# A change to a kernel

A Trainium2 kernel in raw Bass. Each change is traced through the code before it is run; then its result is given, and at the end why.

## The inputs

From the reference program:

~~~python
kernel_name = 'mk_seq_postln_d2_jaxref_r8_61ea13'
~~~

The reference program's inputs, by name, type and shape:

~~~text
L0_attn_x: float32 [1, 2048, 128]
L0_attn_Wq: float32 [128, 128]
L0_attn_bq: float32 [128]
L0_attn_Wk: float32 [128, 32]
L0_attn_bk: float32 [32]
L0_attn_Wv: float32 [128, 32]
L0_attn_bv: float32 [32]
L0_attn_Wo: float32 [128, 128]
L0_attn_bo: float32 [128]
L0_ffn_w1: float32 [128, 512]
L0_ffn_b1: float32 [512]
L0_ffn_w2: float32 [512, 128]
L0_ffn_b2: float32 [128]
L1_attn_Wq: float32 [128, 128]
L1_attn_Wk: float32 [128, 128]
L1_attn_Wv: float32 [128, 128]
L1_attn_Wo: float32 [128, 128]
L1_attn_bo: float32 [128]
L1_ffn_w1_w: float32 [512, 128]
L1_ffn_w1_s: float32 [512]
L1_ffn_w2_w: float32 [512, 128]
L1_ffn_w2_s: float32 [512]
L1_ffn_h1_w: float32 [512, 512]
L1_ffn_h1_s: float32 [512]
L1_ffn_h2_w: float32 [512, 512]
L1_ffn_h2_s: float32 [512]
L1_ffn_w3_w: float32 [128, 512]
L1_ffn_w3_s: float32 [128]
~~~

## The kernel

This version passes the check below. Parts that the changes do not touch are left out, as marked.

~~~python
from contextlib import ExitStack
import concourse.bass as bass
from concourse import mybir
F32 = mybir.dt.float32
BF16 = mybir.dt.bfloat16
ALU = mybir.AluOpType
ACT = mybir.ActivationFunctionType
AX_X = mybir.AxisListType.X
T = 2048
D = 128
H = 16
HD = D // H
P = 128
CH = 512
NC = T // CH
TPC = CH // P
NT = T // P
QUADS = H // 4
HID = 512
KH = HID // P
ROWS = 64
MROW = 6 * HD
NROW = MROW + 3
Q_PARTS = (0, 0, 1, 0, 2, 1)
K_PARTS = (0, 1, 0, 2, 0, 1)
SCALE = float(HD) ** -0.5
EPS = 1e-5
FIRST = ["Wq", "Wqs", "Wk", "Wks", "Wv", "ident"]
FIRST_W = [D, D, D, D, D, P]
VEC = ["bq", "bqs", "bk", "bks"]
REST = ["mask_ts", "mask_st", "Wo", "W1", "W2", "Wq1", "Wk1", "Wv1", "Wo1", "A", "B", "H1", "H2", "W3"]
REST_W = [P, P, D, HID, KH * D, D, D, D, D, HID, HID, KH * HID, KH * HID, KH * D]
COLS = ["b1", "sa", "sb", "s1", "s2"]
def offsets():
    at, off = 0, {}
    for n, w in list(zip(FIRST, FIRST_W)) + [(n, 1) for n in VEC]:
        off[n] = (at, w)
        at += w
    first = at
    for n, w in list(zip(REST, REST_W)) + [(n, KH) for n in COLS]:
        off[n] = (at, w)
        at += w
    return off, first, at
OFF, FIRST_END, PACK_W = offsets()
ROWV = ["bv", "bo", "b2", "bo1", "s3"]
def groups(c):
    full = [[(2 * k, 0, 0), (2 * k + 1, 0, CH)] for k in range(2 * c)]
    wide = [(4 * c, 0, 0), (4 * c + 1, P, CH), (4 * c + 3, 3 * P, CH + 3 * P)]
    narrow = [(4 * c + 2, 2 * P, 0)]
    return full + ([narrow, wide] if c else [wide, narrow])
GROUPS = [groups(c) for c in range(NC)]
STEPS = [len(g) for g in GROUPS]
STEP0 = [sum(STEPS[:c]) for c in range(NC)]
NSTEP = sum(STEPS)
MAXB = [4 * TPC * (c + 1) for c in range(NC)]
MAX0 = [sum(MAXB[:c]) for c in range(NC)]
NMAX = sum(MAXB)
def step_width(tiles):
    return max(col + CH - t0 for _, t0, col in tiles)
MLP1 = [("gate", 0), ("gate", 1), ("h1", 0), ("h1", 1), ("h2", 0), ("h2", 1), ("out", 0), ("gate", 2), ("out", 1),
        ("gate", 3), ("h1", 2), ("h1", 3), ("h2", 2), ("h2", 3), ("out", 2), ("out", 3)]
def mlp1_index(kind, c):
    before = MLP1[:MLP1.index((kind, c))]
    return KH * NC + KH * len([k for k, _ in before if k != "out"])
def program(nc, x_in, xT_in, pack, rows, cos, sin, out):
    with ExitStack() as ctx:
        def sb(name, shape, dt=F32):
            return ctx.enter_context(nc.sbuf_tensor(name, shape, dt))
        def psum(name, shape):
            return ctx.enter_context(nc.psum_tensor(name, shape, F32))
        def sem(name):
            return ctx.enter_context(nc.semaphore(name))
        q_all = nc.dram_tensor("q_all", (H, ROWS, T), BF16).ap()
        k_all = nc.dram_tensor("k_all", (H, ROWS, T), BF16).ap()
        q_quad = q_all.rearrange("(g a h) r t -> g (h r) a t", g=QUADS, a=2)
        k_quad = k_all.rearrange("(g a h) r t -> g (h r) a t", g=QUADS, a=2)
        W = sb("W", [P, PACK_W])
        R = sb("R", [P, len(ROWV), D])
        X = sb("X", [P, NT, D])
        XB = sb("XB", [P, NT, D])
        XT = sb("XT", [P, T])
        ident16 = sb("ident16", [P, P], BF16)
        mask_ts = sb("mask_ts", [P, P], BF16)
        mask_st = sb("mask_st", [P, P], BF16)
        ones = sb("ones", [P, 2 * T], BF16)
        Qn = sb("Qn", [P, 2, CH], BF16)
        Kn = sb("Kn", [P, 2, CH], BF16)
        Qr = sb("Qr", [P, 2, T], BF16)
        Kr = sb("Kr", [P, 2, T], BF16)
        V = sb("V", [P, NT, H, HD])
        Vq = sb("Vq", [P, NT, 4, 32])
        work = sb("work", [P, 8 * 1024])
        probs = work[:, :].rearrange("p (s n) -> p s n", s=8)
        hid = work[:, :].rearrange("p (s k n) -> p s k n", s=4, k=KH)
        O = sb("O", [P, QUADS, T])
        flat = O[:, :, :].rearrange("p g t -> p (g t)")
        uq = flat[:, 0:CH]
        uk = flat[:, CH:2 * CH]
# ... lines 99 to 114 left out
        Y = sb("Y", [P, 2, TPC, D])
# ... lines 116 to 120 left out
        ST = psum("ST", [P, 2, 1024])
        MX = psum("MX", [P, 2, 512])
        OT = psum("OT", [P, 512])
        MT = psum("MT", [P, 512])
        half = [ST[:, b // 2, 512 * (b % 2):512 * (b % 2) + 512] for b in range(4)]
        def w(name, k=0, n=None):
            at, width = OFF[name]
            n = width if n is None else n
            return W[:, at + k * n:at + (k + 1) * n]
        def row(name):
            return R[:, ROWV.index(name), :]
# ... lines 132 to 136 left out
        s_cst = sem("s_cst")
        s_c16 = sem("s_c16")
        s_ones = sem("s_ones")
# ... lines 140 to 154 left out
        s_n = sem("s_n")
        s_kr = [sem(f"s_kr{k}") for k in range(NC)]
        s_qr = [sem(f"s_qr{k}") for k in range(NC)]
# ... lines 158 to 162 left out
        s_mtp = sem("s_mtp")
        s_mrow = sem("s_mrow")
        s_mq = [sem("s_mq0"), sem("s_mq1")]
        s_st = sem("s_st")
        s_exp = sem("s_exp")
        s_pv = sem("s_pv")
        s_oe = sem("s_oe")
        s_turn = sem("s_turn")
        s_rden = sem("s_rden")
# ... lines 172 to 192 left out
        def q_src(c):
            return (Qn, 0) if c == 0 else (Qr, c * CH)
        @block.sync
        def _(sp):
            sp.dma_start(W[:, 0:FIRST_END], pack[:, 0:FIRST_END]).then_inc(s_w1, 16)
            sp.dma_start(XT[:, :], xT_in).then_inc(s_w1, 16)
            sp.dma_start(X[:, :, :], x_in[0].rearrange("(n p) d -> p n d", p=P)).then_inc(s_x, 16)
            sp.dma_start(W[:, FIRST_END:], pack[:, FIRST_END:]).then_inc(s_rest, 16)
            sp.wait_ge(s_cst, 2)
            for dst in (q_all, k_all):
                sp.dma_start(dst[:, MROW:ROWS, :], ones[:, :]).then_inc(s_ones, 16)
            def store_parts(L):
                for c in range(NC):
                    n = NC * L + c
                    for done, parts, which, dst, landed in ((s_q3, q_parts, Q_PARTS, q_all, s_qst),
                                                            (s_k3, k_parts, K_PARTS, k_all, s_kst)):
                        sp.wait_ge(done, n + 1)
                        for term, part in enumerate(which):
                            sp.dma_start(dst[:, HD * term:HD * (term + 1), c * CH:(c + 1) * CH],
                                         parts[n % 2][:, part, :]).then_inc(landed[n % 2], 16)
            def load_first(g):
                for dst, src in ((Qn, q_quad), (Kn, k_quad)):
                    sp.dma_start(dst[:, :, :], src[bass.ds(g, 1), :, :, 0:CH].rearrange("g p a t -> (g p) a t"))\
                      .then_inc(s_n, 16)
            def load_chunk(dst, src, g, k, landed):
                sp.dma_start(dst[:, :, k * CH:(k + 1) * CH],
                             src[bass.ds(g, 1), :, :, k * CH:(k + 1) * CH].rearrange("g p a t -> (g p) a t"))\
                  .then_inc(landed[k], 16)
            def place_max(L, g, c):
                G = QUADS * L + g
                sp.wait_ge(s_mrow, NC * G + c + 1)
                dst, at = q_src(c)
                for j in range(4):
                    p0 = ROWS * (j % 2) + MROW
                    sp.dma_start(dst[p0:p0 + 3, j // 2, at:at + CH], mrow[3 * j:3 * j + 3, c % 2, :])\
                      .then_inc(s_mq[c % 2], 16)
            def quad(L, g, last):
                G = QUADS * L + g
                place_max(L, g, 1)
                if not last:
                    sp.wait_ge(s_st, 4 * (NSTEP * G + STEP0[1]))
                    load_first(g + 1)
                place_max(L, g, 2)
                if not last:
                    sp.wait_ge(s_st, 4 * (NSTEP * G + STEP0[2]))
                    load_chunk(Qr, q_quad, g + 1, 1, s_qr)
                place_max(L, g, 3)
                if not last:
                    sp.wait_ge(s_st, 4 * (NSTEP * G + STEP0[3]))
                    load_chunk(Qr, q_quad, g + 1, 2, s_qr)
                    for k in range(2):
                        sp.wait_ge(s_st, 4 * (NSTEP * G + STEP0[3] + 2 * k + 2))
                        load_chunk(Kr, k_quad, g + 1, k, s_kr)
                    place_max(L, g + 1, 0)
                    for k in range(2, NC):
                        sp.wait_ge(s_st, 4 * (NSTEP * G + STEP0[3] + 2 * k + 2))
                        load_chunk(Kr, k_quad, g + 1, k, s_kr)
                    load_chunk(Qr, q_quad, g + 1, 3, s_qr)
            for L in range(2):
                store_parts(L)
                if L == 0:
                    sp.wait_ge(s_ones, 32)
                for landed in s_qst + s_kst:
                    sp.wait_ge(landed, 16 * 6 * 2 * (L + 1))
                load_first(0)
                for k in range(NC):
                    load_chunk(Kr, k_quad, 0, k, s_kr)
                    if k:
                        load_chunk(Qr, q_quad, 0, k, s_qr)
                place_max(L, 0, 0)
                with sp.Fori(0, QUADS - 1) as g:
                    quad(L, g, False)
                quad(L, QUADS - 1, True)
            o_view = out[0].rearrange("(n p) d -> p n d", p=P)
            for c in range(NC):
                sp.wait_ge(s_ln, 3 * NC + c + 1)
                sp.dma_start(o_view[:, TPC * c:TPC * (c + 1), :], X[:, TPC * c:TPC * (c + 1), :]).then_inc(s_out, 16)
            sp.wait_ge(s_out, 16 * NC)
        @block.gpsimd
        def _(pool):
            pool.memset(ones[:, :], 1.0).then_inc(s_cst, 1)
            pool.memset(mhalf[:, :], -0.5).then_inc(s_cst, 1)
            pool.memset(Vq[:, :, :, :], 0.0).then_inc(s_cst, 1)
            pool.wait_ge(s_cst, 3)
            pool.memset(Vq[:, :, :, HD:HD + 1], 1.0).then_inc(s_cst, 1)
            pool.dma_start(R[:, :, :].rearrange("p a b -> p (a b)"), rows.partition_broadcast(P)).then_inc(s_rows, 16)
            def add_bias(phase, name):
                for c in range(NC):
                    if phase:
                        pool.wait_ge(s_ln, NC * (phase - 1) + c + 1)
                    for i in range(TPC * c, TPC * (c + 1)):
                        ins = pool.tensor_tensor(XB[:, i, :], X[:, i, :], row(name), ALU.add)
                    ins.then_inc(s_xb, 1)
            def split_keys(L):
                for c in range(NC):
                    n = NC * L + c
                    pool.wait_ge(s_k1, n + 1)
                    pool.wait_ge(s_uk, n + 1)
                    pool.tensor_tensor(rk, uk, k_parts[n % 2][:, 0, :], ALU.subtract).then_inc(s_rk, 1)
                    pool.wait_ge(s_k2, n + 1)
                    pool.wait_ge(s_rk, n + 1)
                    pool.tensor_tensor(k_parts[n % 2][:, 2, :], rk, k_parts[n % 2][:, 1, :], ALU.subtract)\
                        .then_inc(s_k3, 1)
            def take_values(L, g, k):
                pool.tensor_copy(Vq[:, TPC * k:TPC * (k + 1), :, 0:HD],
                                 V[:, TPC * k:TPC * (k + 1), bass.ds(4 * g, 4), :]).then_inc(s_vq, 1)
            def attention(L):
                for k in range(NC):
                    pool.wait_ge(s_took, NC * L + k + 1)
                    take_values(L, 0, k)
                with pool.Fori(0, QUADS - 1) as g:
                    for k in range(NC):
                        pool.wait_ge(s_pv, NSTEP * (QUADS * L + g) + STEP0[3] + 2 * k + 2)
                        take_values(L, g + 1, k)
            def powers(phase):
                for c in range(NC):
                    n = NC * phase + c
                    pool.wait_ge(s_mv, n + 1)
                    pool.tensor_scalar(veps[:, n % 2, :], mean_var[:, n % 2, :, 1], EPS, None, ALU.add).then_inc(s_ve, 1)
                    pool.wait_ge(s_ve, n + 1)
                    pool.tensor_tensor(rstd[:, n % 2, :], veps[:, n % 2, :], mhalf[:, :], ALU.pow).then_inc(s_rs, 1)
            split_keys(0)
            pool.wait_ge(s_x, 16)
            pool.wait_ge(s_rows, 16)
            add_bias(0, "bo")
            attention(0)
            powers(0)
            add_bias(1, "b2")
            powers(1)
            add_bias(2, "bo1")
            split_keys(1)
            attention(1)
            powers(2)
            powers(3)
        @block.tensor
        def _(pe):
            def project(L):
                for c in range(NC):
                    n = NC * L + c
                    xt = XT[:, c * CH:(c + 1) * CH]
                    if L == 0:
                        if c == 0:
                            pe.wait_ge(s_w1, 32)
                    else:
                        pe.wait_ge(s_xt, NC + c + 1)
                    if c == 0 and L:
                        pe.wait_ge(s_hr, KH * NC)
                    if n:
                        pe.wait_ge(s_uq, n)
                    if L:
                        pe.matmul(half[0], w("Wq1"), xt, start=True, stop=True).then_inc(s_proj, 1)
                    else:
                        pe.matmul(half[0], w("Wq"), xt, start=True, stop=True)
                        pe.matmul(half[1], w("Wqs"), xt, start=True, stop=True).then_inc(s_proj, 1)
                    if n:
                        pe.wait_ge(s_uk, n)
                    if L:
                        pe.matmul(half[2], w("Wk1"), xt, start=True, stop=True).then_inc(s_proj, 1)
                    else:
                        pe.matmul(half[2], w("Wk"), xt, start=True, stop=True)
                        pe.matmul(half[3], w("Wks"), xt, start=True, stop=True).then_inc(s_proj, 1)
                    if n:
                        pe.wait_ge(s_took, n)
                    if L and c == 0:
                        pe.wait_ge(s_yr, 2 * NC)
                    for i in range(TPC):
                        mm = pe.matmul(MX[:, 0, i * P:(i + 1) * P], XT[:, c * CH + i * P:c * CH + (i + 1) * P],
                                       w("Wv1" if L else "Wv"), start=True, stop=True)
                    mm.then_inc(s_proj, 1)
            def max_block(L, g, c, b):
                n = NMAX * (QUADS * L + g) + MAX0[c] + b
                j, i, k = b % 4, (b // 4) % TPC, b // (4 * TPC)
                p0 = ROWS * (j % 2)
                Q, at = q_src(c)
                K = Kr if c else Kn
                if b == 0:
                    if c:
                        pe.wait_ge(s_qr[c], 16 * (QUADS * L + g + 1))
                        for kk in range(c + 1):
                            pe.wait_ge(s_kr[kk], 16 * (QUADS * L + g + 1))
                    else:
                        pe.wait_ge(s_n, 32 * (QUADS * L + g + 1))
                if not (c == 0 and b < 2 and L == 0 and isinstance(g, int) and g == 0):
                    pe.wait_ge(s_red, n - 1)
                diag = k == c
                width = (i + 1) * P if diag else CH
                mm = pe.matmul(MX[:, b % 2, 0:width], Q[p0:p0 + MROW, j // 2, at + i * P:at + (i + 1) * P],
                               K[p0:p0 + MROW, j // 2, k * CH:k * CH + width], start=True, stop=not diag)
                if diag:
                    mm = pe.matmul(MX[:, b % 2, i * P:(i + 1) * P], ident16[:, :], mask_ts[:, :], start=False,
                                   stop=True)
                mm.then_inc(s_max, 1)
            def max_rows(L, g, c):
                n = NC * (QUADS * L + g) + c
                pe.wait_ge(s_nmax, n + 1)
                pe.wait_ge(s_mrow, n)
                for i in range(TPC):
                    mm = pe.matmul(MT[0:12, i * P:(i + 1) * P],
                                   nmax[:, c % 2, 4 * i:4 * i + 4, :].rearrange("p j k -> p (j k)"), ident16[:, :],
                                   start=True, stop=True)
                mm.then_inc(s_mtp, 1)
            def scores(L, g, c, s, j):
                u = STEP0[c] + s
                idx = 4 * (NSTEP * (QUADS * L + g) + u) + j
                p0 = ROWS * (j % 2)
                Q, at = q_src(c)
                K = Kr if c else Kn
                if s == 0 and j == 0:
                    pe.wait_ge(s_mq[c % 2], 64 * (2 * (QUADS * L + g) + c // 2 + 1))
                if u or j >= 2:
                    pe.wait_ge(s_exp, idx - 1)
                for tile, t0, col in GROUPS[c][s]:
                    diag = tile >= TPC * c
                    dst = ST[:, j % 2, col:col + CH - t0]
                    mm = pe.matmul(dst, K[p0:p0 + NROW, j // 2, tile * P:(tile + 1) * P],
                                   Q[p0:p0 + NROW, j // 2, at + t0:at + CH], start=True, stop=not diag)
                    if diag:
                        mm = pe.matmul(ST[:, j % 2, col:col + P], ident16[:, :], mask_st[:, :], start=False, stop=True)
                mm.then_inc(s_st, 1)
            def sums(L, g, c, s):
                G = QUADS * L + g
                u = STEP0[c] + s
                if s == 0:
                    pe.wait_ge(s_oe, NC * G + c)
                    pe.wait_ge(s_vq, NC * G + c + 1)
                pe.wait_ge(s_exp, 4 * (NSTEP * G + u + 1))
                for tile, t0, col in GROUPS[c][s]:
                    for j in range(4):
                        lastmm = pe.matmul(OT[32 * j:32 * j + 32, t0:CH], Vq[:, tile, j, :],
                                           probs[:, 4 * (u % 2) + j, col:col + CH - t0],
                                           start=(tile == 0), stop=(s == STEPS[c] - 1 and tile == GROUPS[c][s][-1][0]),
                                           skip_group_check=True)
                lastmm.then_inc(s_pv, 1)
            def quad(L, g, last):
                before = None
                for c in range(NC):
                    if c < NC - 1:
                        ahead = (g, c + 1)
                    else:
                        ahead = None if last else (g + 1, 0)
                    nb = MAXB[ahead[1]] if ahead else 0
                    lots = STEPS[c] - 1
                    done = 0
                    for s in range(STEPS[c]):
                        scores(L, g, c, s, 0)
                        scores(L, g, c, s, 1)
                        if before:
                            sums(L, *before)
                        if ahead and s == STEPS[c] - 1:
                            max_rows(L, *ahead)
                        upto = nb * (s + 1) // lots if s < lots else nb
                        mid = (done + upto) // 2
                        for b in range(done, mid):
                            max_block(L, *ahead, b)
                        scores(L, g, c, s, 2)
                        for b in range(mid, upto):
                            max_block(L, *ahead, b)
                        scores(L, g, c, s, 3)
                        done = upto
                        before = (g, c, s)
                sums(L, *before)
            def turned_sums(L):
                pe.wait_ge(s_oe, NC * QUADS * (L + 1))
                pe.wait_ge(s_exp, 4 * NSTEP * QUADS * (L + 1))
                pe.wait_ge(s_red, NMAX * QUADS * (L + 1))
                for step in range(NT + 2):
                    if step < NT:
                        n = NT * L + step
                        if n >= 2:
                            pe.wait_ge(s_attn, n - 1)
                        for g in range(QUADS):
                            mm = pe.transpose(half[n % 2][:, g * P:(g + 1) * P], O[:, g, step * P:(step + 1) * P],
                                              w("ident"))
                        mm.then_inc(s_turn, 1)
                    if 1 <= step <= NT:
                        n = NT * L + step - 1
                        pe.wait_ge(s_attn, n + 1)
                        if n >= 2:
                            pe.wait_ge(s_ate, n - 1)
                        pe.transpose(half[2 + n % 2][:, 0:P], attn[:, n % 2, :], w("ident")).then_inc(s_atp, 1)
                    if step >= 2:
                        tile = step - 2
                        n = NT * L + tile
                        c, i = divmod(tile, TPC)
                        ln = 2 * NC * L + c
                        pe.wait_ge(s_ate, n + 1)
                        if i == 0 and ln >= 2:
                            pe.wait_ge(s_yr, ln - 1)
                        pe.matmul(MX[:, c % 2, i * P:(i + 1) * P], attnT[:, n % 2, :], w("Wo1" if L else "Wo"),
                                  start=True, stop=True).then_inc(s_wo, 1)
                    if step >= 9 and (step - 9) % TPC == 0:
                        channels(2 * NC * L + (step - 9) // TPC)
                channels(2 * NC * L + NC - 1)
            def channels(ln):
                pe.wait_ge(s_ln, ln + 1)
                pe.wait_ge(s_xt, ln)
                if ln % NC == 0:
                    pe.wait_ge(s_mrow, NC * QUADS * (ln // (2 * NC) + 1))
                c = ln % NC
                for i in range(TPC):
                    mm = pe.transpose(MT[:, i * P:(i + 1) * P], X[:, TPC * c + i, :], w("ident"))
                mm.then_inc(s_xtp, 1)
            def out_product(ln, slot, weight):
                c = ln % NC
                pe.wait_ge(s_yr, ln - 1)
                for i in range(TPC):
                    for k in range(KH):
                        mm = pe.matmul(MX[:, c % 2, i * P:(i + 1) * P], hid[:, slot, k, i * P:(i + 1) * P],
                                       w(weight, k, D), start=(k == 0), stop=(k == KH - 1))
                mm.then_inc(s_y, 1)
            def mlp0():
                pe.wait_ge(s_ate, NT)
                for step in range(NC + 2):
                    if step < NC:
                        pe.wait_ge(s_xt, step + 1)
                        for m in range(KH):
# ... lines 509 to 511 left out
                            pe.matmul(half[n % 2], w("W1", m, P), XT[:, step * CH:(step + 1) * CH],
                                      start=True, stop=True).then_inc(s_ha, 1)
                    if 1 <= step <= NC:
                        pe.wait_ge(s_hr, KH * step)
# ... lines 516 to 518 left out
            def mlp1():
                pe.wait_ge(s_ate, 2 * NT)
                for kind, c in MLP1:
                    if kind == "out":
                        pe.wait_ge(s_hr, mlp1_index("h2", c) + KH)
                        out_product(3 * NC + c, c % 2, "W3")
                        continue
                    at = mlp1_index(kind, c)
                    if kind == "gate":
                        pe.wait_ge(s_xt, 2 * NC + c + 1)
# ... lines 529 to 532 left out
                    for m in range(KH):
                        n = at + m
                        pe.wait_ge(s_hr, n - 1)
                        if kind == "gate":
                            pe.matmul(half[n % 2], w("A", m, P), XT[:, c * CH:(c + 1) * CH], start=True, stop=True)\
                              .then_inc(s_ha, 1)
                            b = KH * c + m
                            if b >= 2:
                                pe.wait_ge(s_hm, b - 1)
                            pe.matmul(half[2 + b % 2], w("B", m, P), XT[:, c * CH:(c + 1) * CH], start=True, stop=True)\
                              .then_inc(s_hb, 1)
                        else:
                            slot = c % 2 if kind == "h1" else 2 + c % 2
                            weight = "H1" if kind == "h1" else "H2"
                            for k in range(KH):
                                mm = pe.matmul(half[n % 2], w(weight, k, HID)[:, m * P:(m + 1) * P], hid[:, slot, k, :],
                                               start=(k == 0), stop=(k == KH - 1))
                            mm.then_inc(s_ha, 1)
            for L in range(2):
                project(L)
                if L == 0:
                    pe.wait_ge(s_rest, 16)
                    pe.wait_ge(s_c16, 3)
                    pe.wait_ge(s_cst, 4)
                pe.wait_ge(s_uk, NC * (L + 1))
                pe.wait_ge(s_took, NC * (L + 1))
                for b in range(MAXB[0]):
                    max_block(L, 0, 0, b)
                max_rows(L, 0, 0)
                with pe.Fori(0, QUADS - 1) as g:
                    quad(L, g, False)
                quad(L, QUADS - 1, True)
                turned_sums(L)
                (mlp1 if L else mlp0)()
        @block.scalar
        def _(act):
            def split(L):
                for c in range(NC):
                    n = NC * L + c
                    for u, r, parts, ready, rest, one, two, landed, scale in (
                            (uq, rq, q_parts, s_uq, s_rq, s_q1, s_q2, s_qst, SCALE),
                            (uk, rk, k_parts, s_uk, s_rk, s_k1, s_k2, s_kst, 1.0)):
                        act.wait_ge(ready, n + 1)
                        if n >= 2:
                            act.wait_ge(landed[n % 2], 96 * (n // 2))
                        act.activation(parts[n % 2][:, 0, :], u, ACT.Copy, scale=scale).then_inc(one, 1)
                        act.wait_ge(rest, n + 1)
                        act.activation(parts[n % 2][:, 1, :], r, ACT.Copy).then_inc(two, 1)
                    if L == 0 and c + 2 < NC:
                        load_angles(c + 2)
            def keep_rows(L, g, c):
                n = NC * (QUADS * L + g) + c
                act.wait_ge(s_mtp, n + 1)
                act.wait_ge(s_mq[c % 2], 64 * (2 * (QUADS * L + g) + c // 2))
                act.activation(mrow[:, c % 2, :], MT[0:12, :], ACT.Copy).then_inc(s_mrow, 1)
            def keep_sums(L, g, c):
                act.wait_ge(s_pv, NSTEP * (QUADS * L + g) + STEP0[c] + STEPS[c])
                act.activation(O[:, bass.ds(g, 1), c * CH:(c + 1) * CH].rearrange("p g t -> p (g t)"), OT[:, :],
                               ACT.Copy).then_inc(s_oe, 1)
            def quad(L, g, last):
                G = QUADS * L + g
                for c in range(NC):
                    for s in range(STEPS[c]):
                        u = STEP0[c] + s
                        width = step_width(GROUPS[c][s])
                        for j in range(4):
                            if j == 2 and s == 0 and c:
                                keep_sums(L, g, c - 1)
                            if j == 2 and s == STEPS[c] - 1 and not (last and c == NC - 1):
                                keep_rows(L, *((g, c + 1) if c < NC - 1 else (g + 1, 0)))
                            idx = 4 * (NSTEP * G + u) + j
                            act.wait_ge(s_st, idx + 1)
                            if u >= 2:
                                act.wait_ge(s_pv, NSTEP * G + u - 1)
                            act.activation(probs[:, 4 * (u % 2) + j, 0:width], ST[:, j % 2, 0:width], ACT.Exp)\
                               .then_inc(s_exp, 1)
                keep_sums(L, g, NC - 1)
            def keep_channels(ln):
                act.wait_ge(s_xtp, ln + 1)
                c = ln % NC
                act.activation(XT[:, c * CH:(c + 1) * CH], MT[:, :], ACT.Copy).then_inc(s_xt, 1)
            def keep_attention(L):
                for tile in range(NT):
                    n = NT * L + tile
                    act.wait_ge(s_atp, n + 1)
                    if n >= 2:
                        act.wait_ge(s_wo, n - 1)
                    act.activation(attnT[:, n % 2, :], half[2 + n % 2][:, 0:P], ACT.Copy).then_inc(s_ate, 1)
                    if tile >= 8 and (tile - 8) % TPC == 0:
                        keep_channels(2 * NC * L + (tile - 8) // TPC)
                for c in (2, 3):
                    keep_channels(2 * NC * L + c)
            def mlp0():
                for step in range(NC + 2):
                    if step < NC:
                        for m in range(KH):
                            n = KH * step + m
                            act.wait_ge(s_ha, n + 1)
                            act.activation(hid[:, step, m, :], half[n % 2], ACT.Gelu,
                                           bias=w("b1", m, 1)).then_inc(s_hr, 1)
                    if step >= 2:
                        keep_channels(NC + step - 2)
            def mlp1():
                for kind, c in MLP1:
# ... lines 637 to 639 left out
                    if kind == "gate" and c >= 2:
                        act.wait_ge(s_y, NC + c - 1)
                    for m in range(KH):
                        n = at + m
                        act.wait_ge(s_ha, n + 1)
                        if kind == "gate":
                            act.activation(hid[:, c % 2, m, :], half[n % 2], ACT.Silu,
# ... lines 647 to 653 left out
            def load_angles(c):
                if c >= 2:
                    act.wait_ge(s_rot, 2 * (c - 2) + 2)
                for f, table in enumerate((cos, sin)):
                    act.dma_start(angles[:, c % 2, f, :], table[:, c * CH:(c + 1) * CH]).then_inc(s_ang[c % 2], 16)
            load_angles(0)
            load_angles(1)
# ... lines 661 to 669 left out
        def _(dve):
            def project(L):
                for c in range(NC):
                    n = NC * L + c
                    if L == 0:
                        dve.wait_ge(s_ang[c % 2], 32 * (c // 2 + 1))
                    for qk, (u, t, r, ready, b) in enumerate(((uq, tq, rq, s_uq, "bq"), (uk, tk, rk, s_uk, "bk"))):
                        dve.wait_ge(s_proj, 3 * n + qk + 1)
                        if n:
                            dve.wait_ge(s_k3 if qk else s_q3, n)
                        if L == 0:
                            dve.scalar_tensor_tensor(u, half[2 * qk], w(b), angles[:, c % 2, 0, :], ALU.add, ALU.mult)
                            dve.scalar_tensor_tensor(t, half[2 * qk + 1], w(b + "s"), angles[:, c % 2, 1, :], ALU.add,
                                                     ALU.mult).then_inc(s_rot, 1)
                            dve.wait_ge(s_rot, 2 * n + qk + 1)
                            dve.tensor_tensor(u, u, t, ALU.add).then_inc(ready, 1)
                        else:
                            dve.tensor_copy(u, half[2 * qk]).then_inc(ready, 1)
                    dve.wait_ge(s_proj, 3 * n + 3)
                    dst = V[:, TPC * c:TPC * (c + 1), :, :].rearrange("p n h d -> p n (h d)")
                    src = MX[:, 0, :].rearrange("p (n e) -> p n e", n=TPC)
                    if L == 0:
                        dve.tensor_tensor(dst, src, row("bv").unsqueeze(1).to_broadcast([P, TPC, D]), ALU.add)\
                           .then_inc(s_took, 1)
                    else:
                        dve.tensor_copy(dst, src).then_inc(s_took, 1)
                    dve.wait_ge(s_q1, n + 1)
                    dve.wait_ge(s_uq, n + 1)
                    dve.scalar_tensor_tensor(rq, uq, SCALE, q_parts[n % 2][:, 0, :], ALU.mult, ALU.subtract)\
                       .then_inc(s_rq, 1)
                    dve.wait_ge(s_q2, n + 1)
                    dve.wait_ge(s_rq, n + 1)
                    dve.tensor_tensor(q_parts[n % 2][:, 2, :], rq, q_parts[n % 2][:, 1, :], ALU.subtract)\
                       .then_inc(s_q3, 1)
            def max_chunk(L, g, c):
                G = QUADS * L + g
                for b in range(MAXB[c]):
                    n = NMAX * G + MAX0[c] + b
                    j, i, k = b % 4, (b // 4) % TPC, b // (4 * TPC)
                    width = (i + 1) * P if k == c else CH
                    dve.wait_ge(s_max, n + 1)
                    dve.reduce_max(maxp[:, c % 2, 4 * i + j, k:k + 1], MX[:, b % 2, 0:width], AX_X).then_inc(s_red, 1)
                n = NC * G + c
                dve.wait_ge(s_red, NMAX * G + MAX0[c] + MAXB[c])
                dve.reduce_max(mx[:, c % 2, :], maxp[:, c % 2, :, 0:c + 1], AX_X).then_inc(s_comb, 1)
                dve.wait_ge(s_comb, 4 * n + 1)
                if c >= 2 or not isinstance(g, int) or G >= 1:
                    dve.wait_ge(s_mtp, n - 1)
                nm = nmax[:, c % 2, :, :]
                dve.tensor_scalar(nm[:, :, 0], mx[:, c % 2, :], -1.0, None, ALU.mult).then_inc(s_comb, 1)
                dve.wait_ge(s_comb, 4 * n + 2)
                dve.scalar_tensor_tensor(mres[:, c % 2, :], mx[:, c % 2, :], -1.0, nm[:, :, 0], ALU.mult, ALU.subtract)\
                   .then_inc(s_comb, 1)
                dve.wait_ge(s_comb, 4 * n + 3)
                dve.tensor_copy(nm[:, :, 1], mres[:, c % 2, :]).then_inc(s_comb, 1)
                dve.wait_ge(s_comb, 4 * n + 4)
                dve.tensor_tensor(nm[:, :, 2], mres[:, c % 2, :], nm[:, :, 1], ALU.subtract).then_inc(s_nmax, 1)
            def quad(L, g, last):
                for c in range(1, NC):
                    max_chunk(L, g, c)
                if not last:
                    max_chunk(L, g + 1, 0)
            def branch(ln, product_done, count):
                c = ln % NC
                y = Y[:, ln % 2, :, :]
                bank = MX[:, c % 2, :].rearrange("p (n e) -> p n e", n=TPC)
                dve.wait_ge(product_done, count)
                if ln < 3 * NC:
                    dve.wait_ge(s_xb, ln + 1)
                    dve.tensor_tensor(y, bank, XB[:, TPC * c:TPC * (c + 1), :], ALU.add).then_inc(s_yr, 1)
                else:
                    dve.tensor_tensor(y, bank, row("s3").unsqueeze(1).to_broadcast([P, TPC, D]), ALU.mult)\
                       .then_inc(s_t3, 1)
                    dve.wait_ge(s_t3, c + 1)
                    dve.tensor_tensor(y, y, X[:, TPC * c:TPC * (c + 1), :], ALU.add).then_inc(s_yr, 1)
                dve.wait_ge(s_yr, ln + 1)
                for i in range(TPC):
                    ins = dve.bn_stats(stats[:, ln % 2, i, :], Y[:, ln % 2, i, :])
                ins.then_inc(s_bn, 1)
                dve.wait_ge(s_bn, ln + 1)
                for i in range(TPC):
                    ins = dve.bn_aggr(mean_var[:, ln % 2, i, :], stats[:, ln % 2, i, :])
                ins.then_inc(s_mv, 1)
            def normalise(ln):
                c = ln % NC
                dve.wait_ge(s_rs, ln + 1)
                for i in range(TPC):
                    ins = dve.tensor_scalar(X[:, TPC * c + i, :], Y[:, ln % 2, i, :], mean_var[:, ln % 2, i, 0:1],
                                            rstd[:, ln % 2, i:i + 1], ALU.subtract, ALU.mult)
                ins.then_inc(s_ln, 1)
            def attention_out(L):
                for tile in range(NT):
                    n = NT * L + tile
                    dve.wait_ge(s_turn, n + 1)
                    bank = half[n % 2].rearrange("p (h e) -> p h e", h=H)
# ... lines 765 to 768 left out
                    dve.tensor_tensor(attn[:, n % 2, :].rearrange("p (h e) -> p h e", h=H), bank[:, :, 0:HD],
                                      rden[:, n % 2, :].unsqueeze(2).to_broadcast([P, H, HD]), ALU.mult)\
                       .then_inc(s_attn, 1)
                    if tile >= 5 and (tile - 5) % TPC == 0:
                        c = (tile - 5) // TPC
                        branch(2 * NC * L + c, s_wo, NT * L + TPC * (c + 1))
                    if tile >= 7 and (tile - 7) % TPC == 0:
                        normalise(2 * NC * L + (tile - 7) // TPC)
                branch(2 * NC * L + 3, s_wo, NT * (L + 1))
                normalise(2 * NC * L + 3)
            def mlp0():
                for c in range(NC + 1):
                    if c < NC:
                        branch(NC + c, s_y, c + 1)
                    if c:
                        normalise(NC + c - 1)
# ... lines 785 to 788 left out
                            b = KH * c + m
                            dve.wait_ge(s_hb, b + 1)
                            dve.wait_ge(s_hr, mlp1_index("gate", c) + m + 1)
                            h = hid[:, c % 2, m, :]
                            dve.scalar_tensor_tensor(h, half[2 + b % 2], w("sb", m, 1), h, ALU.mult, ALU.mult)\
                               .then_inc(s_hm, 1)
                    if kind == "out":
                        branch(3 * NC + c, s_y, NC + c + 1)
                        normalise(3 * NC + c)
            dve.wait_ge(s_w1, 32)
            dve.tensor_copy(ident16[:, :], w("ident")).then_inc(s_c16, 1)
            dve.wait_ge(s_rows, 16)
            for L in range(2):
                project(L)
                if L == 0:
                    dve.wait_ge(s_rest, 16)
                    dve.tensor_copy(mask_ts[:, :], w("mask_ts")).then_inc(s_c16, 1)
                    dve.tensor_copy(mask_st[:, :], w("mask_st")).then_inc(s_c16, 1)
                max_chunk(L, 0, 0)
                with dve.Fori(0, QUADS - 1) as g:
                    quad(L, g, False)
                quad(L, QUADS - 1, True)
                attention_out(L)
                (mlp1 if L else mlp0)()
def kernel(**inputs):
# ... lines 814 to 821 left out
    def tiles(m):
        return m.reshape(-1, P, m.shape[1]).transpose(1, 0, 2).reshape(P, -1)
    def cols(v):
        return v.reshape(-1, P).T
# ... lines 826 to 847 left out
    for name, (at, width) in OFF.items():
# ... lines 849 to 853 left out
    args = [nc.dram_tensor(k, v.shape, mb.dt.from_np(v.dtype), kind="ExternalInput").ap() for k, v in arrays.items()]
    args.append(nc.dram_tensor("y_out", (1, T, D), mb.dt.float32, kind="ExternalOutput").ap())
# ... lines 856 to 859 left out
~~~

## The check

Each version is built for the chip and then run in the instruction-level simulator with its race detector on. The run must end, and the outputs must be finite and agree with the reference within bounds. A version can fail by a data race, a semaphore race, a deadlock, NaN or inf, wrong values, a read of memory that it has not written, or a refusal by the build. The simulator fills memory that was never written with NaN and refuses most reads of bytes that still belong to an earlier tile.

## Change 1, to the kernel above

~~~diff
--- before.py
+++ after.py
@@ -20,7 +20,6 @@
 KH = HID // P
 ROWS = 64
 MROW = 6 * HD
-NROW = MROW + 3
 Q_PARTS = (0, 0, 1, 0, 2, 1)
 K_PARTS = (0, 1, 0, 2, 0, 1)
 SCALE = float(HD) ** -0.5
@@ -82,11 +81,11 @@
         ident16 = sb("ident16", [P, P], BF16)
         mask_ts = sb("mask_ts", [P, P], BF16)
         mask_st = sb("mask_st", [P, P], BF16)
-        ones = sb("ones", [P, 2 * T], BF16)
+        fill = sb("fill", [P, 2, 2 * T], BF16)
         Qn = sb("Qn", [P, 2, CH], BF16)
-        Kn = sb("Kn", [P, 2, CH], BF16)
+        Kn = sb("Kn", [P, 2, 2, CH], BF16)
         Qr = sb("Qr", [P, 2, T], BF16)
-        Kr = sb("Kr", [P, 2, T], BF16)
+        Kr = sb("Kr", [P, 2, 2, T], BF16)
         V = sb("V", [P, NT, H, HD])
         Vq = sb("Vq", [P, NT, 4, 32])
         work = sb("work", [P, 8 * 1024])
@@ -199,8 +198,8 @@
             sp.dma_start(X[:, :, :], x_in[0].rearrange("(n p) d -> p n d", p=P)).then_inc(s_x, 16)
             sp.dma_start(W[:, FIRST_END:], pack[:, FIRST_END:]).then_inc(s_rest, 16)
             sp.wait_ge(s_cst, 2)
-            for dst in (q_all, k_all):
-                sp.dma_start(dst[:, MROW:ROWS, :], ones[:, :]).then_inc(s_ones, 16)
+            for f, dst in enumerate((q_all, k_all)):
+                sp.dma_start(dst[:, MROW:ROWS, :], fill[:, f, :]).then_inc(s_ones, 16)
             def store_parts(L):
                 for c in range(NC):
                     n = NC * L + c
@@ -211,13 +210,19 @@
                             sp.dma_start(dst[:, HD * term:HD * (term + 1), c * CH:(c + 1) * CH],
                                          parts[n % 2][:, part, :]).then_inc(landed[n % 2], 16)
             def load_first(g):
-                for dst, src in ((Qn, q_quad), (Kn, k_quad)):
-                    sp.dma_start(dst[:, :, :], src[bass.ds(g, 1), :, :, 0:CH].rearrange("g p a t -> (g p) a t"))\
-                      .then_inc(s_n, 16)
-            def load_chunk(dst, src, g, k, landed):
-                sp.dma_start(dst[:, :, k * CH:(k + 1) * CH],
-                             src[bass.ds(g, 1), :, :, k * CH:(k + 1) * CH].rearrange("g p a t -> (g p) a t"))\
-                  .then_inc(landed[k], 16)
+                sp.dma_start(Qn[:, :, :], q_quad[bass.ds(g, 1), :, :, 0:CH].rearrange("g p a t -> (g p) a t"))\
+                  .then_inc(s_n, 16)
+                load_keys(Kn, g, 0, s_n)
+            def load_keys(K, g, k, landed):
+                for h in range(2):
+                    p0 = ROWS * h
+                    sp.dma_start(K[p0:p0 + ROWS, :, h, k * CH:(k + 1) * CH],
+                                 k_quad[bass.ds(g, 1), p0:p0 + ROWS, :, k * CH:(k + 1) * CH]
+                                 .rearrange("g p a t -> (g p) a t")).then_inc(landed, 16)
+            def load_queries(g, k):
+                sp.dma_start(Qr[:, :, k * CH:(k + 1) * CH],
+                             q_quad[bass.ds(g, 1), :, :, k * CH:(k + 1) * CH].rearrange("g p a t -> (g p) a t"))\
+                  .then_inc(s_qr[k], 16)
             def place_max(L, g, c):
                 G = QUADS * L + g
                 sp.wait_ge(s_mrow, NC * G + c + 1)
@@ -235,19 +240,19 @@
                 place_max(L, g, 2)
                 if not last:
                     sp.wait_ge(s_st, 4 * (NSTEP * G + STEP0[2]))
-                    load_chunk(Qr, q_quad, g + 1, 1, s_qr)
+                    load_queries(g + 1, 1)
                 place_max(L, g, 3)
                 if not last:
                     sp.wait_ge(s_st, 4 * (NSTEP * G + STEP0[3]))
-                    load_chunk(Qr, q_quad, g + 1, 2, s_qr)
+                    load_queries(g + 1, 2)
                     for k in range(2):
                         sp.wait_ge(s_st, 4 * (NSTEP * G + STEP0[3] + 2 * k + 2))
-                        load_chunk(Kr, k_quad, g + 1, k, s_kr)
+                        load_keys(Kr, g + 1, k, s_kr[k])
                     place_max(L, g + 1, 0)
                     for k in range(2, NC):
                         sp.wait_ge(s_st, 4 * (NSTEP * G + STEP0[3] + 2 * k + 2))
-                        load_chunk(Kr, k_quad, g + 1, k, s_kr)
-                    load_chunk(Qr, q_quad, g + 1, 3, s_qr)
+                        load_keys(Kr, g + 1, k, s_kr[k])
+                    load_queries(g + 1, 3)
             for L in range(2):
                 store_parts(L)
                 if L == 0:
@@ -256,9 +261,9 @@
                     sp.wait_ge(landed, 16 * 6 * 2 * (L + 1))
                 load_first(0)
                 for k in range(NC):
-                    load_chunk(Kr, k_quad, 0, k, s_kr)
+                    load_keys(Kr, 0, k, s_kr[k])
                     if k:
-                        load_chunk(Qr, q_quad, 0, k, s_qr)
+                        load_queries(0, k)
                 place_max(L, 0, 0)
                 with sp.Fori(0, QUADS - 1) as g:
                     quad(L, g, False)
@@ -270,10 +275,11 @@
             sp.wait_ge(s_out, 16 * NC)
         @block.gpsimd
         def _(pool):
-            pool.memset(ones[:, :], 1.0).then_inc(s_cst, 1)
+            pool.memset(fill[:, 0, :], 0.0).then_inc(s_cst, 1)
+            pool.memset(fill[:, 1, :], 1.0).then_inc(s_cst, 1)
             pool.memset(mhalf[:, :], -0.5).then_inc(s_cst, 1)
             pool.memset(Vq[:, :, :, :], 0.0).then_inc(s_cst, 1)
-            pool.wait_ge(s_cst, 3)
+            pool.wait_ge(s_cst, 4)
             pool.memset(Vq[:, :, :, HD:HD + 1], 1.0).then_inc(s_cst, 1)
             pool.dma_start(R[:, :, :].rearrange("p a b -> p (a b)"), rows.partition_broadcast(P)).then_inc(s_rows, 16)
             def add_bias(phase, name):
@@ -362,22 +368,21 @@
             def max_block(L, g, c, b):
                 n = NMAX * (QUADS * L + g) + MAX0[c] + b
                 j, i, k = b % 4, (b // 4) % TPC, b // (4 * TPC)
-                p0 = ROWS * (j % 2)
                 Q, at = q_src(c)
                 K = Kr if c else Kn
                 if b == 0:
                     if c:
                         pe.wait_ge(s_qr[c], 16 * (QUADS * L + g + 1))
                         for kk in range(c + 1):
-                            pe.wait_ge(s_kr[kk], 16 * (QUADS * L + g + 1))
+                            pe.wait_ge(s_kr[kk], 32 * (QUADS * L + g + 1))
                     else:
-                        pe.wait_ge(s_n, 32 * (QUADS * L + g + 1))
+                        pe.wait_ge(s_n, 48 * (QUADS * L + g + 1))
                 if not (c == 0 and b < 2 and L == 0 and isinstance(g, int) and g == 0):
                     pe.wait_ge(s_red, n - 1)
                 diag = k == c
                 width = (i + 1) * P if diag else CH
-                mm = pe.matmul(MX[:, b % 2, 0:width], Q[p0:p0 + MROW, j // 2, at + i * P:at + (i + 1) * P],
-                               K[p0:p0 + MROW, j // 2, k * CH:k * CH + width], start=True, stop=not diag)
+                mm = pe.matmul(MX[:, b % 2, 0:width], Q[:, j // 2, at + i * P:at + (i + 1) * P],
+                               K[:, j // 2, j % 2, k * CH:k * CH + width], start=True, stop=not diag)
                 if diag:
                     mm = pe.matmul(MX[:, b % 2, i * P:(i + 1) * P], ident16[:, :], mask_ts[:, :], start=False,
                                    stop=True)
@@ -394,7 +399,6 @@
             def scores(L, g, c, s, j):
                 u = STEP0[c] + s
                 idx = 4 * (NSTEP * (QUADS * L + g) + u) + j
-                p0 = ROWS * (j % 2)
                 Q, at = q_src(c)
                 K = Kr if c else Kn
                 if s == 0 and j == 0:
@@ -404,8 +408,8 @@
                 for tile, t0, col in GROUPS[c][s]:
                     diag = tile >= TPC * c
                     dst = ST[:, j % 2, col:col + CH - t0]
-                    mm = pe.matmul(dst, K[p0:p0 + NROW, j // 2, tile * P:(tile + 1) * P],
-                                   Q[p0:p0 + NROW, j // 2, at + t0:at + CH], start=True, stop=not diag)
+                    mm = pe.matmul(dst, K[:, j // 2, j % 2, tile * P:(tile + 1) * P],
+                                   Q[:, j // 2, at + t0:at + CH], start=True, stop=not diag)
                     if diag:
                         mm = pe.matmul(ST[:, j % 2, col:col + P], ident16[:, :], mask_st[:, :], start=False, stop=True)
                 mm.then_inc(s_st, 1)
@@ -413,7 +417,8 @@
                 G = QUADS * L + g
                 u = STEP0[c] + s
                 if s == 0:
-                    pe.wait_ge(s_oe, NC * G + c)
+                    if c:
+                        pe.wait_ge(s_oe, NC * G + c)
                     pe.wait_ge(s_vq, NC * G + c + 1)
                 pe.wait_ge(s_exp, 4 * (NSTEP * G + u + 1))
                 for tile, t0, col in GROUPS[c][s]:
@@ -451,8 +456,8 @@
                         done = upto
                         before = (g, c, s)
                 sums(L, *before)
+                pe.wait_ge(s_oe, NC * (QUADS * L + g + 1))
             def turned_sums(L):
-                pe.wait_ge(s_oe, NC * QUADS * (L + 1))
                 pe.wait_ge(s_exp, 4 * NSTEP * QUADS * (L + 1))
                 pe.wait_ge(s_red, NMAX * QUADS * (L + 1))
                 for step in range(NT + 2):
@@ -552,8 +557,8 @@
                 project(L)
                 if L == 0:
                     pe.wait_ge(s_rest, 16)
-                    pe.wait_ge(s_c16, 3)
-                    pe.wait_ge(s_cst, 4)
+                    pe.wait_ge(s_c16, 7)
+                    pe.wait_ge(s_cst, 5)
                 pe.wait_ge(s_uk, NC * (L + 1))
                 pe.wait_ge(s_took, NC * (L + 1))
                 for b in range(MAXB[0]):
@@ -583,7 +588,6 @@
             def keep_rows(L, g, c):
                 n = NC * (QUADS * L + g) + c
                 act.wait_ge(s_mtp, n + 1)
-                act.wait_ge(s_mq[c % 2], 64 * (2 * (QUADS * L + g) + c // 2))
                 act.activation(mrow[:, c % 2, :], MT[0:12, :], ACT.Copy).then_inc(s_mrow, 1)
             def keep_sums(L, g, c):
                 act.wait_ge(s_pv, NSTEP * (QUADS * L + g) + STEP0[c] + STEPS[c])
@@ -713,8 +717,6 @@
                 dve.wait_ge(s_red, NMAX * G + MAX0[c] + MAXB[c])
                 dve.reduce_max(mx[:, c % 2, :], maxp[:, c % 2, :, 0:c + 1], AX_X).then_inc(s_comb, 1)
                 dve.wait_ge(s_comb, 4 * n + 1)
-                if c >= 2 or not isinstance(g, int) or G >= 1:
-                    dve.wait_ge(s_mtp, n - 1)
                 nm = nmax[:, c % 2, :, :]
                 dve.tensor_scalar(nm[:, :, 0], mx[:, c % 2, :], -1.0, None, ALU.mult).then_inc(s_comb, 1)
                 dve.wait_ge(s_comb, 4 * n + 2)
@@ -795,6 +797,9 @@
                     if kind == "out":
                         branch(3 * NC + c, s_y, NC + c + 1)
                         normalise(3 * NC + c)
+            for K in (Kn, Kr):
+                for h in range(2):
+                    dve.memset(K[ROWS * (1 - h):ROWS * (2 - h), :, h, :], 0.0).then_inc(s_c16, 1)
             dve.wait_ge(s_w1, 32)
             dve.tensor_copy(ident16[:, :], w("ident")).then_inc(s_c16, 1)
             dve.wait_ge(s_rows, 16)
~~~

### Trace

**Step 1. The hunks in order.**
- `NROW` is deleted.
- `ones` [P, 2T] becomes `fill` [P, 2, 2T]. `Kn` and `Kr` gain a head dimension of 2.
- The fill DMAs send `fill[:, 0]` to `q_all` and `fill[:, 1]` to `k_all`, rows 48..63.
- `load_chunk` splits into `load_keys` (two DMAs of 64 partitions) and `load_queries`.
- Pool has one more memset on `s_cst`; its wait goes from 3 to 4.
- `max_block` and `scores` contract over 128 partitions. The `s_kr` wait is 32 per quad and the `s_n` wait 48.
- `sums` waits on `s_oe` only for `c > 0`. `quad` ends with `pe.wait_ge(s_oe, NC * (QUADS * L + g + 1))`, and `turned_sums` loses its `s_oe` wait.
- PE start waits: `s_c16` 7, `s_cst` 5.
- `keep_rows` loses its `s_mq` wait, and `max_chunk` its `s_mtp` wait.
- DVE begins with four memsets of K halves.

**Step 2. Fill and `s_cst`.** Pool increments in order: fill 0 gives 1, fill 1 gives 2, `mhalf` 3, `Vq` zeros 4, the `Vq` ones column 5. SP waits for 2, which now means both fill planes. The rewrite of `Vq` waits for 4. PE waits for 5. Each source is 128 x 4096 = 524288 elements, and the destination is 16 x 16 x 2048 = 524288. The names are written before they are read.

**Step 3. Does every row of K get a writer?** For h=0 the memset covers `K[64:128, :, 0, :]` and the DMA `K[0:64, :, 0, ...]`. For h=1 the memset covers `K[0:64, :, 1, :]` and the DMA `K[64:128, :, 1, ...]`. The four pieces are disjoint and complete. The `s_c16` count is four memsets, ident16 and two masks, so 7 means all; PE waits 7 before the first `max_block`. Starts at 0 and 64 with 64 partitions are ordinary operands.

**Step 4. Load counts.** `load_first` adds 16 (Qn) and 2 x 16 (Kn) = 48, and PE waits `48 * (G + 1)`. `load_keys(Kr, ...)` adds 32 to `s_kr[k]`, matching `32 * (G + 1)`; `s_qr` stays at 16. At G=0 the waits are 48, 32, 16; at G=7 they are 384, 256, 128. Can a later load's increment meet an earlier wait? Kr chunk 0 of g+1 is issued after `s_st` reaches two steps of chunk 3. PE passed its last `s_kr[0]` wait in chunk 2, so no.

**Step 5. Arithmetic with 128 rows.** For head j, `K[:, j // 2, j % 2]` is zero in the other head's 64 rows, and Q there holds loaded finite values, so those rows add 0. In the own head, rows 0..47 give the product. Rows 48..63 of K are ones. In `max_block`, Q rows 48..63 are the zero fill, so the maximum is unchanged. In `scores`, rows 48..50 hold the three parts of minus the maximum and rows 51..63 are 0. The result equals the former 51-row one.

**Step 6. A newly widened read: can `place_max` write Q rows 48..50 while `max_block` reads them?** `place_max` waits `s_mrow >= NC * G + c + 1`. That increment comes from `keep_rows`, after `s_mtp` from `max_rows`, after `s_nmax`, after `s_red` for all `MAXB[c]` blocks, each after its `s_max`. All reads of that Q chunk by `max_block` are finished. Rows 48..50 are also zero again for the next quad, because `load_first` and `load_queries` bring in all 64 rows per head, and PE waits for them before block 0.

**Step 7. Reloads over old readers.** GROUPS[3] has 8 steps, with tiles 2k, 2k+1 in step k for the first six. Kr chunk k uses steps 2k and 2k+1, and the load waits for `2 * k + 2` steps. Chunk 3's `max_block` reads came during chunk 2, earlier on PE. The Trainium skill's TensorE page states that matmuls start and complete in program order, so `s_st` covers them. Qn and Kn reload after `STEP0[1]`, Qr 1 after `STEP0[2]`, Qr 2 after `STEP0[3]`, Qr 3 at the end; each chunk's scores are over.

**Step 8. `mrow` without the `s_mq` wait.** ACT for index n overwrites the slot that `place_max` n-2 read. Before the scores of n-2, PE waits `s_mq[c % 2]` for that very placement. Example: for (g+1, 0) the earlier one is (g, 2), and `scores(g, 2, 0, 0)` waits 64 x (2G + 2). `max_rows` for n is issued later, in the last step of chunk n-1, and its `s_mtp` is what ACT awaits. The chain DMA, `s_mq`, PE, `s_mtp`, ACT holds. For n = 0 and 1 there is no earlier reader.

**Step 9. `nmax` without the `s_mtp` wait.** DVE for n overwrites what `max_rows` n-2 reads. DVE has waited on `s_max` for the blocks of n. PE issues those in chunk n-1, while `max_rows` n-2 sat in the last step of chunk n-3. Blocks never trail into the last step after `max_rows`: `upto` reaches nb at s = lots - 1. For c=0, lots = 1 and nb = 32 all fall in s=0. In-order matmul completion closes this too. At the start of L=1, chunk 0's blocks follow all of L=0.

**Step 10. OT and `s_oe`.** For c=0 the former reader is `keep_sums(g-1, 3)`, the 4G-th increment. The previous quad now ends by waiting for 4G. For c = 1 the wait is 4G + 1. The last quad ends with 16 or 32, which is what `turned_sums` dropped. Could the new wait hang? ACT's last `keep_sums` needs `s_pv` from the final `sums`, issued just before, and its last `keep_rows` needs `max_rows(g+1, 0)`, already issued and fed by DVE and loaded chunks. ACT's `keep_rows` waits for nothing in the next quad. SP's `place_max(g+1, 0)` is not needed by ACT here. It ends.

**Step 11. Space.** Growth is 8192 + 2048 + 8192 = 18432 bytes. The printed buffers sum to 194400 bytes: W 33376, R 2560, X/XB/XT 24576, small bf16 768, fill 16384, Q/K 30720, V/Vq 16384, work and O 65536, Y 4096. The usable size is about 212992. The unseen ones include `mrow`, `attn`, `attnT`, `nmax` and statistics, near 5.5 KiB by their printed uses. Where `q_parts`, `k_parts` and `angles` live is left out; `uq` and `uk` lie inside O. The total cannot be formed exactly, and nothing printed shows an overflow.

**Step 12. Left-out lines.** Parts of `attention_out`, `kernel`, `mlp0` and `mlp1` are unseen; no printed line uses `NROW`, `ones` or `load_chunk` any more.

**Step 13. Weighing.** No fault was found. The removed waits are implied by PE order and remaining semaphores. The riskiest access is `max_block` reading Q rows 48..50, closed by `sp.wait_ge(s_mrow, NC * G + c + 1)`. The remaining doubt is SBUF room. The forecast is that the version passes.

Verdict before the run: it passes the check (chance of passing: 87 in 100).

### Result

The version passed the check.

## Why change 1 passed

A near version failed with a data race:

~~~text
RaceCondition: Serialization hazard (Pool instruction with Q7 core 4 writing SBUF partitions 64-79 then Pool instruction with Q7 core 0 writing SBUF partitions 64-79): the earlier instruction is Pool instruction #8 and engine Pool is only synchronized with Pool instructions through #4 when the current instruction issues; two Q7 cores both reading, or both writing, the same 16 SBUF partitions at the same time can corrupt data and hang the Pool engine (seen on trn2 hardware). Make the Pool engine wait for the earlier instruction's completion before it issues the current one.
Earlier instruction:
[cut]
~~~

From that version to this one:

~~~diff
--- before.py
+++ after.py
@@ -280,8 +280,5 @@
             pool.memset(mhalf[:, :], -0.5).then_inc(s_cst, 1)
             pool.memset(Vq[:, :, :, :], 0.0).then_inc(s_cst, 1)
-            for K in (Kn, Kr):
-                for h in range(2):
-                    pool.memset(K[ROWS * (1 - h):ROWS * (2 - h), :, h, :], 0.0).then_inc(s_cst, 1)
-            pool.wait_ge(s_cst, 8)
+            pool.wait_ge(s_cst, 4)
             pool.memset(Vq[:, :, :, HD:HD + 1], 1.0).then_inc(s_cst, 1)
             pool.dma_start(R[:, :, :].rearrange("p a b -> p (a b)"), rows.partition_broadcast(P)).then_inc(s_rows, 16)
@@ -561,6 +558,6 @@
                 if L == 0:
                     pe.wait_ge(s_rest, 16)
-                    pe.wait_ge(s_c16, 3)
-                    pe.wait_ge(s_cst, 9)
+                    pe.wait_ge(s_c16, 7)
+                    pe.wait_ge(s_cst, 5)
                 pe.wait_ge(s_uk, NC * (L + 1))
                 pe.wait_ge(s_took, NC * (L + 1))
@@ -801,4 +798,7 @@
                         branch(3 * NC + c, s_y, NC + c + 1)
                         normalise(3 * NC + c)
+            for K in (Kn, Kr):
+                for h in range(2):
+                    dve.memset(K[ROWS * (1 - h):ROWS * (2 - h), :, h, :], 0.0).then_inc(s_c16, 1)
             dve.wait_ge(s_w1, 32)
             dve.tensor_copy(ident16[:, :], w("ident")).then_inc(s_c16, 1)
~~~

The easiest place to break was the zeroing of the unused halves of `Kn` and `Kr`, where operands begin at partition 64. The line that keeps it right is `dve.memset(K[ROWS * (1 - h):ROWS * (2 - h), :, h, :], 0.0)`, which runs on VectorE.

The near version issued the same memsets from Pool, directly after `pool.memset(Vq[:, :, :, :], 0.0)`, with the wait only after them. For h=0 the operand is `K[64:128, ...]`. Pool's cores are counted from the operand's start, so core 0 writes partitions 64-79; a memset of all 128 partitions writes them with core 4. Those are the two cores in the message. It is cut before naming the earlier instruction, likely the `Vq` memset. The buffers differ, so ordinary overlap of bytes is not the issue.

The deciding rule is the message's: two Q7 cores must not both write the same 16 partitions unsynchronised. The GPSIMD page adds that consecutive Pool instructions are no barrier between cores.

In the passing version the printed Pool memsets cover every partition of their tensors from the first one (the last memset takes only one column of `Vq`), so each core keeps its own partitions. The DVE increments are covered by `pe.wait_ge(s_c16, 7)`. The dropped waits hold through PE order, as traced.

On a chip. No chip run of this version is shown, and a pass in the simulator leaves that open.

The trace in hindsight. The forecast was right. Steps 8 to 10 decided it, showing that the remaining semaphores and PE's order replace the three removed or moved waits; the counts there and the 194400 bytes in step 11 recount correctly. Step 3 proves that the zeroed halves are complete and waited for, yet says nothing of why the engine issuing them matters, which is where the near version broke. Step 11 rested partly on a guess about left-out buffers, and step 12 on left-out lines; the build's success settles the space doubt.

To carry over. When memsets of partial partition ranges are added, check the issuing engine: on Pool, an operand starting at partition 64 puts other Q7 cores on partitions that a preceding full-height instruction may still be writing, so a completion wait is needed between them.
